# A change to a kernel

A Trainium2 kernel in raw Bass. Each change is traced through the code before it is run; then its result is given, and at the end why.

## The inputs

From the reference program:

~~~python
kernel_name = 'mk_gnn_preln_d1_gnn_r8_57709c'
_drawn_inputs = setup_inputs
def setup_inputs(seed: int=0):
    np.random.seed(seed)
    _w = jnp.asarray
    def _rec_inputs():
        import jax
        import jax.numpy as jnp
        _gk = jax.random.key(seed)
        x = -0.0003713 + 1 * jax.random.normal(jax.random.fold_in(_gk, 1), (12500, 128), jnp.float32)
        src = jax.random.randint(jax.random.fold_in(_gk, 2), (200000,), 0, 12500, jnp.int32)
        dst = jax.random.randint(jax.random.fold_in(_gk, 3), (200000,), 0, 12500, jnp.int32)
        _o = jnp.argsort(dst, stable=True)
        src = src[_o]
        dst = dst[_o]
        return (x, src, dst)
    x, src, dst = _rec_inputs()
    def _L0_gnn_setup():
        import jax, jax.numpy as jnp
        import numpy as np
        N, E, D, H = (12500, 75000, 128, 512)
        key = jax.random.key(seed)
        ks = jax.random.split(key, 9)
        s = 0.05
        return {'z': jax.random.normal(ks[0], (N, D), dtype=jnp.float32), 'edge_index': jax.random.randint(ks[1], (2, E), 0, N, dtype=jnp.int64), 'Wg': jax.random.normal(ks[2], (D, D), dtype=jnp.float32) * s, 'Ws': jax.random.normal(ks[3], (D, D), dtype=jnp.float32) * s, 'bg': jnp.zeros((D,), dtype=jnp.float32), 'W1': jax.random.normal(ks[4], (D, H), dtype=jnp.float32) * s, 'b1': jnp.zeros((H,), dtype=jnp.float32), 'W2': jax.random.normal(ks[5], (H, H), dtype=jnp.float32) * s, 'b2': jnp.zeros((H,), dtype=jnp.float32), 'W3': jax.random.normal(ks[6], (H, D), dtype=jnp.float32) * s, 'b3': jnp.zeros((D,), dtype=jnp.float32)}
    _L0_gnn_all = _L0_gnn_setup()
    _L0_gnn_in = {k: v for k, v in _L0_gnn_all.items() if k in ('Wg', 'Ws', 'bg', 'W1', 'b1', 'W2', 'b2', 'W3', 'b3')}
    del _L0_gnn_all
    return {'x': x, 'src': src, 'dst': dst, 'L0_gnn_Wg': _L0_gnn_in['Wg'], 'L0_gnn_Ws': _L0_gnn_in['Ws'], 'L0_gnn_bg': _L0_gnn_in['bg'], 'L0_gnn_W1': _L0_gnn_in['W1'], 'L0_gnn_b1': _L0_gnn_in['b1'], 'L0_gnn_W2': _L0_gnn_in['W2'], 'L0_gnn_b2': _L0_gnn_in['b2'], 'L0_gnn_W3': _L0_gnn_in['W3'], 'L0_gnn_b3': _L0_gnn_in['b3']}
def setup_inputs(seed=0):
    import zlib
    import numpy as np
    out = dict(_drawn_inputs(seed))
    spreads = {'L0_gnn_bg': (0.0, 0.1),
     'L0_gnn_b1': (0.0, 0.1),
     'L0_gnn_b2': (0.0, 0.1),
     'L0_gnn_b3': (0.0, 0.1)}
    factors = {}
    for name, (base, spread) in spreads.items():
        noise = np.random.default_rng([zlib.crc32(name.encode()), seed]).standard_normal(out[name].shape)
        drawn = base * np.exp(spread * noise) if base else spread * noise
        out[name] = jnp.asarray(drawn.astype(out[name].dtype))
    for name, factor in factors.items():
        out[name] = (out[name] * factor).astype(out[name].dtype)
    return out
~~~

## The kernel

This version passes the check below. Parts that the changes do not touch are left out, as marked.

~~~python
from contextlib import ExitStack
import numpy as np
import concourse.bass as bass
from concourse import mybir
ALU = mybir.AluOpType
ACT = mybir.ActivationFunctionType
AX = mybir.AxisListType
F32 = mybir.dt.float32
F16 = mybir.dt.float16
I32 = mybir.dt.int32
P = 128
ROWS = 16
DVE_ROWS = 2
GT = 8
RG = 8
RING = RG * GT
RW = 258
EARLY_STEPS = 2
BLK = 256
SUB = 128
W = 19
REACH = 21
PB = 31
PERIOD_STEPS = (4, 2, 4) * 6
UT = 36
UCH = 4
CT = UT // UCH
PIECE = 6
WIDEST = 7
WSLOTS = 4
PAIRS_BETWEEN = (1, 1, 2, 1, 1, 2, 1, 2, 1, 1, 2, 1, 1, 2, 1, 2)
ARENA = 29638
SCALE = 1024.0
FAR = 32.0
EPS = 1e-5
def at(eng, sem, value):
    if not isinstance(value, int) or value > 0:
        eng.wait_ge(sem, value)
def wait_alone(eng, sem, value, passed):
    eng.wait_ge(sem, value)
    eng.sem_inc(passed)
def gnn_program(nc, x, src, dst, Wg, Ws, bg, W1, b1, W2, b2, W3, b3, out):
    N, D = x.shape
    E = src.shape[0]
    H = W1.shape[1]
    HC = H // P
    NT = BLK // P
    TILES = -(-E // P)
    BLOCKS = -(-N // BLK)
    SUBS = BLOCKS * NT
    UNITS = BLOCKS - PB
    STEPS = PB * NT
    GROUPS = 2 * STEPS + 1
    CHUNK = P * ROWS
    CHUNKS = N // CHUNK
    REST = N - CHUNKS * CHUNK
    RP, RR = REST // 2, 2
    TC = CHUNKS + 1
    IC = -(-TILES // P)
    STRIP = IC * P
    FULLQ = E // STRIP
    ODD = E % STRIP
    TB = -(-IC // 4)
    PAD_FROM = FULLQ // 32 * 32
    OFF = 2 * N
    MEAN_BUFS = 4
    HI = 8 * CHUNKS + 1
    HG = HI + HI % 2
    PAIRS = -(-HI // 2)
    PIECES = [(a, a + PIECE if a + WIDEST < HI else HI) for a in range(0, HI - 1, PIECE)]
    NP = len(PIECES)
    UT0 = PB * BLK * E // (N * P) - 20
    UC = IC * P - UT0
    assert D == P and ROWS == 2 * GT and UNITS == len(PERIOD_STEPS) and STEPS == EARLY_STEPS + sum(PERIOD_STEPS) and REST <= 2 * P
    assert REST and REST % 2 == 0 and ODD and CHUNKS >= 3 and HI <= P and NP == 2 * WSLOTS and PIECE % 2 == 0
    assert max(hi - lo for lo, hi in PIECES) == WIDEST and PAIRS == 3 + sum(PAIRS_BETWEEN) and len(PAIRS_BETWEEN) == HC * HC
    assert RG == 8 and TILES > 3 * 512 and TILES - 512 * 3 <= 512
    assert 8 * GROUPS - W == 16 * (STEPS - 1) - 16 + REACH
    def window_first(s):
        return 16 * s - 16
    def is_unit(m):
        return m >= PB
    PERIODS, ORDER = [], []
# ... lines 84 to 88 left out
    LAST_UNIT, LAST_POOL = len(ORDER), len(ORDER) + 1
    ORDER += [BLOCKS - 1, PB - 1]
    PLACE = {m: k for k, m in enumerate(ORDER)}
    assert sorted(ORDER) == list(range(BLOCKS))
    with ExitStack() as ctx:
        def sb(name, shape, dt):
            return ctx.enter_context(nc.sbuf_tensor(name, shape, dt))
        def sem(name):
            return ctx.enter_context(nc.semaphore(name))
        table = nc.dram_tensor("h_table", (N, 2 * D), F16, kind="Internal").ap()
        codes_dram = nc.dram_tensor("unit_codes", (HI, P), F16, kind="Internal").ap()
        wg = sb("wg", [P, D], F32)
        ws = sb("ws", [P, D], F32)
        w1 = sb("w1", [P, H], F32)
        w2 = sb("w2", [P, HC, H], F32)
        w3 = sb("w3", [P, HC, D], F32)
        bgc = sb("bgc", [P, 1], F32)
        b1c = sb("b1c", [P, HC], F32)
        b2c = sb("b2c", [P, HC], F32)
        b3c = sb("b3c", [P, 1], F32)
        outT = sb("outT", [P, BLK], F32)
        ident = sb("ident", [P, P], F32)
        ident16 = sb("ident16", [P, P], F16)
        iota = sb("iota", [P, BLK], F32)
        ones32 = sb("ones32", [1, P], F32)
        ones16 = sb("ones16", [P, P], F16)
        ones_col = sb("ones_col", [P, 1], F32)
        threshold = sb("threshold", [P, 1], F32)
        base_tab = sb("base_tab", [P, SUBS], F32)
        first_row = sb("first_row", [1, SUBS], F32)
        iota16 = sb("iota16", [P, P], F16)
        node16 = sb("node16", [P, BLK], F16)
        code_ptr = sb("code_ptr", [P, 2], F32)
        before16 = sb("before16", [P, P], F16)
        eps = sb("eps", [P, 1], F32)
        primed = sb("primed", [P, 1], F32)
        dense = sb("dense", [P, (2 * HC + 3) * BLK + NT * D], F32)
        ring = sb("ring", [P, RING * RW], F16)
        ring_tiles = ring[:].rearrange("p (t w) -> p t w", w=RW)
        STAGED = 2 * IC * P
        stage = ring[:, 0:2 * STAGED].bitcast(I32).rearrange("p (k c e) -> p k c e", k=2, c=IC)
        stage_rows = ring[:, 0:2 * STAGED].bitcast(I32).rearrange("p (k e) -> p k e", k=2)
        stagef = ring[:, RING * RW - 2 * STAGED:].bitcast(F32).rearrange("p (k c e) -> p k c e", k=2, c=IC)
        idx_all = sb("idx_all", [P, IC * P], I32)
        dst_all = sb("dst_all", [P, IC * P], F32)
        idx_by_chunk = idx_all[:].rearrange("p (q c) -> p c q", c=IC)
        dst_by_chunk = dst_all[:].rearrange("p (q c) -> p c q", c=IC)
        begun = sb("begun", [P, 1], F32)
        reach_row = dense[0:1, 2 * GT * P:2 * GT * P + SUBS]
        lead_row = sb("lead_row", [1, SUBS], I32)
        unit_reach = sb("unit_reach", [1, UNITS], F32)
        unit_row = sb("unit_row", [1, UNITS], I32)
        general_idx = sb("general_idx", [P, 1], I32)
        counts = sb("counts", [P, SUBS], F32)
        total = sb("total", [P, 1], F32)
        weight = sb("weight", [P, 2], F32)
        sub_share = sb("sub_share", [P, 2], F32)
        high_part = sb("high_part", [P, 2, D], F32)
        unit_weight = sb("unit_weight", [P, NT], F32)
        unit_share = sb("unit_share", [P, NT], F32)
        unit_high = high_part
        mean_rows = sb("mean_rows", [P, MEAN_BUFS + NT, D], F32)
        group_all = sb("group_all", [P, UC], F16)
        code_all = sb("code_all", [P, UC], F16)
        inside = sb("inside", [P, UT], F32)
        outside = sb("outside", [P, UT], F32)
        earlier_sum = outside
        group16 = sb("group16", [P, 2 * UT], F16)
# ... lines 157 to 160 left out
        general = sb("general", [1, 1], I32)
        xin = sb("xin", [P, CHUNKS * ROWS + RR, D], F32)
        tab = xin[:].bitcast(F16)
        arena = sb("arena", [P, ARENA], F16)
        A_LB = HI * RW
        A_COUNT = A_LB + UT * HG
        A_EARLIER = A_COUNT + UT // 2 * HG
        A_PAY = A_EARLIER + UT * UT
        A_OHR = A_PAY + 2 * UT * HI
        A_W = A_OHR + 2 * CT * P
# ... lines 171 to 182 left out
        assert HG % 2 == 0 and UT % 4 == 0 and HI <= HG
        hval = arena[:, A_OHR:A_OHR + 4 * ROWS * (D + 2)].bitcast(F32).rearrange("p (s r d) -> p s r d", s=2, r=ROWS)
        SPLIT = 2 * UC
        split = [arena[:, k * SPLIT:(k + 1) * SPLIT].bitcast(I32) for k in range(8)]
        norm = arena[:, 0:4 * ROWS * 13].bitcast(F32)
        stats = norm[:, 0:12 * ROWS].rearrange("p (s r k) -> p s r k", s=2, k=6)
        pair_sums = norm[:, 12 * ROWS:16 * ROWS].rearrange("p (s r k) -> p s r k", s=2, k=2)
        apart, variance = (norm[:, k * ROWS:(k + 2) * ROWS].rearrange("p (s r) -> p s r", s=2) for k in (16, 18))
        sdev, scale, shift = (norm[:, k * ROWS:(k + 2) * ROWS].rearrange("p (s r) -> p s r", s=2) for k in (20, 22, 24))
        onehot = sb("onehot", [P, 2, W, P], F16)
        mask = onehot[:].rearrange("p b j w -> p (b j w)")[:, 0:TILES]
        tblk = sb("tblk", [P, 3, NT, 2 * D], F16)
        xblk = sb("xblk", [P, 3, NT, D], F32)
        SLOTS = 3
        h2T = dense[:, 0:HC * BLK].rearrange("p (c n) -> p c n", c=HC)
        h3T = dense[:, HC * BLK:2 * HC * BLK].rearrange("p (c n) -> p c n", c=HC)
        hownT, meanT, h1T = (dense[:, (2 * HC + k) * BLK:(2 * HC + k + 1) * BLK] for k in range(3))
        preT = dense[:, 2 * HC * BLK:(2 * HC + 2) * BLK]
        count = arena[:, 0:2 * BLK].bitcast(F32)
        share = arena[:, 2 * BLK:4 * BLK].bitcast(F32)
        oblk = dense[:, (2 * HC + 3) * BLK:].rearrange("p (t d) -> p t d", t=NT)
        banks = ctx.enter_context(nc.psum_tensor("banks", [P, 8, 512], F32))
        flat_ps = banks[:].rearrange("p b c -> p (b c)")
# ... lines 206 to 224 left out
        first_ps = flat_ps[:, 2 * 512:2 * 512 + TILES]
        begun_ps = banks[0:1, 6, 0:P]
        verdict_ps = banks[0:1, 7, 0:1]
        gen_sum_ps = banks[:, 0, 0:BLK]
# ... lines 229 to 259 left out
        high_ready = sem("high_ready")
        pair_ready = sem("pair_ready")
# ... lines 262 to 331 left out
        def ring_column(slot):
            if isinstance(slot, int):
                return ring[:, slot * RW:slot * RW + 2 * D + 1]
            return ring[:, bass.ds(slot * RW, 2 * D + 1)]
        def window_slot(q, lead, j):
            if q == 0:
                return j
            first = window_first(q) % RING + j
            if first + REACH < RING:
                return lead + first
            if first >= RING:
                return lead + (first - RING)
            return (lead + first) & (RING - 1)
        def chunk_rows(c):
            if c < CHUNKS:
                return P, ROWS, xin[:, c * ROWS:(c + 1) * ROWS]
            return RP, RR, xin[:, CHUNKS * ROWS:CHUNKS * ROWS + RR]
        def dve_rows(c):
            return max(1, DVE_ROWS * chunk_rows(c)[1] // ROWS)
        def table_whole(eng):
            for s in range(2):
                eng.wait_ge(table_in[s], 16 * ((TC + 1 - s) // 2))
        def over_blocks(eng, step):
            step(0, 0)
            with eng.Fori(1, BLOCKS - 1) as m:
                step(m, m)
            step(BLOCKS - 1, BLOCKS - 1)
        def again_over_blocks(eng, step):
            with eng.Fori(0, BLOCKS - 1) as m:
                step(m, m + BLOCKS)
            step(BLOCKS - 1, 2 * BLOCKS - 1)
        def over_all_tiles(eng, m, step):
            step(0, m * TILES + 1)
            with eng.Fori(1, TILES - 1) as t:
                step(t, m * TILES + t + 1)
            step(TILES - 1, (m + 1) * TILES)
        def is_general(eng):
            eng.wait_ge(general_ready, 1)
            return eng.value_load(general[0:1, 0:1], min_val=0, max_val=1) > 0
        def block_rows(m):
            if isinstance(m, int) and m == BLOCKS - 1:
                left = N - m * BLK
                return [(t, min(P, left - t * P)) for t in range(NT) if left > t * P]
            return None
        def width(m):
            return N - m * BLK if isinstance(m, int) and m == BLOCKS - 1 else BLK
        def slot_use(k):
            return k % SLOTS, k // SLOTS + 1
        def mean_of(m):
            if is_unit(m):
                return unit_mean_done, NT * (m - PB + 1), MEAN_BUFS
            return mean_done, NT * (m + 1), m % 2 * NT
        block = ctx.enter_context(nc.Block())
        @block.sync
        def _(sp):
            for c in range(CHUNKS):
                sp.dma_start(xin[:, c * ROWS:(c + 1) * ROWS], x_chunk[c]).then_inc(x_in[c], 16)
            sp.dma_start(xin[0:RP, CHUNKS * ROWS:CHUNKS * ROWS + RR], x_rest).then_inc(x_in[CHUNKS], 16)
            for to, frm in ((wg[:], Wg), (ws[:], Ws), (w1[:], W1),
                            (w2[:], W2.rearrange("(k p) n -> p k n", p=P)),
# ... lines 392 to 396 left out
                sp.dma_start(to, frm, allow_slow_non_contiguous=frm is not W1).then_inc(weights_in, 16)
            for c in range(TC):
                p, rows, _held = chunk_rows(c)
                sp.wait_ge(pair_ready, c + 1)
                sp.dma_start(t_chunk[c] if c < CHUNKS else t_rest, tab[0:p, c * ROWS:c * ROWS + rows]
                             ).then_inc(table_in[c % 2], 16)
            def parts_of(m):
                parts = block_rows(m) or [(0, BLK)]
                return [(t, n, 16 * NT // len(parts)) for t, n in parts]
            def rows(dram, m, t, n):
                if n == BLK:
                    return dram[bass.ds(m * BLK, BLK), :].rearrange("(t p) d -> p t d", t=NT)
                return dram[m * BLK + t * P:m * BLK + t * P + n, :]
            def held(buf, t, n):
                return buf if n == BLK else buf[0:n, t]
            def load_table(m, slot, tsem):
                for t, n, inc in parts_of(m):
                    sp.dma_start(held(tblk[:, slot], t, n), rows(table, m, t, n)).then_inc(tsem, inc)
            def load_x(m, slot, xsem):
                for t, n, inc in parts_of(m):
                    sp.dma_start(held(xblk[:, slot], t, n), rows(x, m, t, n)).then_inc(xsem, inc)
            def store_block(m, k):
                sp.wait_ge(oblk_ready, k + 1)
                for t, n, inc in parts_of(m):
                    sp.dma_start(rows(out, m, t, n), held(oblk, t, n)).then_inc(out_in, inc)
            def load_first(m, slot):
                load_table(m, slot, tblk_in[slot])
                load_x(m, slot, xblk_in[slot])
            def store_and_load(m, k, slot, following):
                if following is not None:
                    sp.wait_ge(pre_turned, k + 1)
                    load_table(following, slot, tblk_in[slot])
                store_block(m, k)
                if following is not None:
                    load_x(following, slot, xblk_in[slot])
            def spread_codes(n):
                sp.wait_ge(qlT_ready, n + 1)
                sp.dma_start(codes_dram, qlT[0:HI]).then_inc(codes_out, 16)
                sp.wait_ge(codes_out, 16 * (n + 1))
                sp.dma_start(codes, codes_dram.rearrange("(o g) w -> o (g w)", o=1).partition_broadcast(P)
                             ).then_inc(codes_in, 16)
            def again(m, k):
                sp.wait_ge(oblk_ready, k)
                load_table(m, 0, gen_tblk_in)
                load_x(m, 0, gen_xblk_in)
                store_block(m, k)
            table_whole(sp)
            def finish_block(k):
                slot, _use = slot_use(k)
                store_and_load(ORDER[k], k, slot, ORDER[k + SLOTS] if k + SLOTS < BLOCKS else None)
# ... lines 447 to 459 left out
            with sp.If(repeat):
                again_over_blocks(sp, again)
                sp.wait_ge(out_in, 2 * 16 * NT * BLOCKS)
        @block.gpsimd
        def _(pool):
            nc.gpsimd.memset(ident[:], 0.0).then_inc(ident_zero, 1)
            pool.wait_ge(ident_zero, 1)
            nc.gpsimd.affine_select(out=ident[:], in_=ident[:], compare_op=ALU.not_equal, fill=1.0, base=0,
                                    pattern=[[-1, P]], channel_multiplier=1).then_inc(ident_ready, 1)
            nc.gpsimd.iota(iota[:], pattern=[[1, BLK]], base=0, channel_multiplier=0,
                           allow_small_or_imprecise_dtypes=True).then_inc(iota_ready, 1)
            pool.wait_ge(ident_ready, 1)
            nc.gpsimd.tensor_copy(ident16[:], ident[:]).then_inc(ident_ready, 1)
            nc.gpsimd.iota(threshold[:], pattern=[[0, 1]], base=0, channel_multiplier=SUB,
                           allow_small_or_imprecise_dtypes=True).then_inc(iota_ready, 1)
            nc.gpsimd.iota(base_tab[:, 0:STEPS], pattern=[[SUB, STEPS]], base=0, channel_multiplier=0,
                           allow_small_or_imprecise_dtypes=True).then_inc(iota_ready, 1)
            nc.gpsimd.iota(base_tab[:, STEPS:SUBS], pattern=[[SUB, SUBS - STEPS]], base=STEPS * SUB - 1, channel_multiplier=0,
                           allow_small_or_imprecise_dtypes=True).then_inc(iota_ready, 1)
            nc.gpsimd.iota(first_row[:], pattern=[[16, SUBS]], base=-15, channel_multiplier=0,
                           allow_small_or_imprecise_dtypes=True).then_inc(iota_ready, 1)
            table_whole(pool)
            pool.wait_ge(turned, 2 * TB)
            pool.wait_ge(idx_turned, TB)
            def gather_group(g):
                for j in range(GT):
                    nc.gpsimd.indirect_dma_start(
                        out=ring_tiles[:, g % RG * GT + j, 0:2 * D], out_offset=None, in_=table,
                        in_offset=bass.IndirectOffsetOnAxis(ap=idx_all[:, g * GT + j:g * GT + j + 1], axis=0),
                    ).then_inc(gathered[g % RG], 16)
            for pair in range(GROUPS // 2):
                if pair >= RG // 2:
                    wait_alone(pool, seg_done, pair - 2, issuing)
                gather_group(2 * pair)
                gather_group(2 * pair + 1)
            wait_alone(pool, seg_done, GROUPS // 2 - 2, issuing)
            gather_group(GROUPS - 1)
            with pool.If(is_general(pool)):
                def gather_tile(t, n):
                    wait_alone(pool, gen_idx_ready, n, issuing)
                    nc.gpsimd.indirect_dma_start(
                        out=ring_tiles[:, 0, 0:2 * D], out_offset=None, in_=table,
                        in_offset=bass.IndirectOffsetOnAxis(ap=general_idx[:, 0:1], axis=0),
                    ).then_inc(gen_gathered, 16)
                with pool.Fori(0, BLOCKS) as m:
                    pool.sem_inc(gen_counting)
                    over_all_tiles(pool, m, gather_tile)
                    wait_alone(pool, gen_seg, (m + 1) * TILES, issuing)
                    pool.inc_swdge_sem([gen_gathered], [16 * TILES], mode="sub")
        @block.tensor
        def _(pe):
# ... lines 511 to 525 left out
            pe.wait_ge(begun_ready, 1)
            nc.tensor.matmul(begun_ps, begun[:], ident[:], start=True, stop=True).then_inc(begun_turned, 1)
            def begin_sums(s):
                at(pe, mean_done, s)
                for g in range(2 * s + 1 if s else 0, 2 * s + 3):
                    pe.wait_ge(gathered[g % RG], 16 * GT * (g // RG + 1))
                pe.wait_ge(onehot_ready, s + 1)
                if s == 0:
                    return None
                return pe.value_load(lead_row[0:1, s:s + 1], min_val=0, max_val=REACH)
            def sum_tiles(s, lead, tiles):
                for j in tiles:
                    mm = nc.tensor.matmul(main_ps[:, 0:2 * D + 1], onehot[:, s % 2, j, :],
                                          ring_column(window_slot(s, lead, j)), start=(j == 0), stop=(j == W - 1))
                    if j == W - 1:
                        mm.then_inc(seg_done, 1)
            def segment(s):
                sum_tiles(s, begin_sums(s), range(W))
            def some(total, of, part):
                return range(total * part // of, total * (part + 1) // of)
            def turn_own(slot):
                for t in range(NT):
                    for half in range(2):
                        mm = nc.tensor.matmul(own_ps[:, t * P:(t + 1) * P], tblk[:, slot, t, half * D:(half + 1) * D],
                                              ident16[:], start=(half == 0), stop=(half == 1))
                return mm
            def turn_rows(k, slot, use, means, mean_count, buf):
                at(pe, pre_ready, k)
                pe.wait_ge(tblk_in[slot], 16 * NT * use)
                turn_own(slot)
                pe.wait_ge(means, mean_count)
                for t in range(NT):
                    mm = nc.tensor.transpose(mean_ps[:, t * P:(t + 1) * P], mean_rows[:, buf + t, :], ident[:])
                mm.then_inc(pre_turned, 1)
            def turn(k):
                slot, use = slot_use(k)
                turn_rows(k, slot, use, *mean_of(ORDER[k]))
            def carry_groups(n):
                pe.wait_ge(group_count_ready, n + 1)
                at(pe, oblk_ready, PLACE[PERIODS[n - 1][1][0]] if n else 0)
                for t in range(UT // 4):
                    mm = nc.tensor.matmul(carry_ps, before16[:], group_count[:, t, 0:HI], start=(t == 0), stop=(t == UT // 4 - 1))
                mm.then_inc(carry_done, 1)
            def place_chunk(n, c):
                if c == 0:
                    at(pe, pair_taken, PAIRS * n)
                pe.wait_ge(oh_rank_ready, UCH * n + c + 1)
                for t in range(CT):
                    mm = nc.tensor.matmul(q_ps, oh_rank[:, c % 2, t],
                                          oh_pay[:, c * CT + t].rearrange("p k g -> p (k g)"),
                                          start=(c == 0 and t == 0), stop=(c == UCH - 1 and t == CT - 1))
                mm.then_inc(q_done, 1)
            def turn_codes(n):
                pe.wait_ge(q_ready, n + 1)
                nc.tensor.transpose(qT_ps, q_sb[:], ident[:]).then_inc(qT_done, 1)
# ... lines 581 to 613 left out
            def layer1(m, k, again=False):
                w = width(m)
                pe.wait_ge(pre_ready, k + 1)
                nc.tensor.matmul(l1_ps[:, 0:w], ws[:], hownT[:, 0:w], start=True, stop=False)
                if again:
                    pe.wait_ge(gen_mean_ready, k - BLOCKS + 1)
                nc.tensor.matmul(l1_ps[:, 0:w], wg[:], meanT[:, 0:w], start=False, stop=True).then_inc(l1_done, 1)
            def layer2(m, k, beside=None):
                w = width(m)
                pe.wait_ge(h1_ready, k + 1)
                for c in range(HC):
                    if c == 0:
                        at(pe, outT_ready, k)
                    mm = nc.tensor.matmul(l2_ps[c][:, 0:w], w1[:, c * P:(c + 1) * P], h1T[:, 0:w],
                                          start=True, stop=True)
                    if c % 2:
                        mm.then_inc(l2_done, 1)
                    if beside:
                        beside(c)
# ... lines 633 to 646 left out
            def layer4(k, beside=None):
                for q in range(HC):
                    if q in (0, HC - 1):
                        pe.wait_ge(h3_ready, HC * k + (HC if q else HC - 1))
                    mm = nc.tensor.matmul(outT_ps, w3[:, q], h3T[:, q], start=(q == 0), stop=(q == HC - 1))
                    if q == HC - 1:
                        mm.then_inc(outT_done, 1)
                    if beside:
                        beside(q)
            def turn_out(k, carried=0):
                pe.wait_ge(outT_ready, k + 1)
                at(pe, oblk_ready, k)
                at(pe, carry_taken, carried)
                for t in range(NT):
                    mm = nc.tensor.transpose(out_ps[:, t], outT[:, t * P:(t + 1) * P], ident[:])
                mm.then_inc(l4_done, 1)
            def general_sums(m):
                wait_alone(pe, gen_counting, m + 1, pe_passed)
                def sum_tile(t, n):
                    first = isinstance(t, int) and t == 0
                    last = isinstance(t, int) and t == TILES - 1
                    pe.wait_ge(gen_gathered, 16 * (t + 1))
                    pe.wait_ge(gen_onehot, n)
                    to_nodes = onehot[:, 0, 0:NT, :].rearrange("p t w -> p (t w)")
                    for half in range(2):
                        nc.tensor.matmul(gen_sum_ps, ring_tiles[:, 0, half * D:(half + 1) * D], to_nodes,
                                         start=(first and half == 0), stop=(last and half == 1))
                    nc.tensor.matmul(gen_count_ps, ones16[:], to_nodes, start=first, stop=last
                                     ).then_inc(gen_seg, 1)
                over_all_tiles(pe, m, sum_tile)
            def dense_block(m, k):
                pe.wait_ge(pre_ready, k)
                pe.wait_ge(gen_tblk_in, 16 * NT * (k - BLOCKS + 1))
                turn_own(0).then_inc(pre_turned, 1)
                layer1(m, k, True)
                layer2(m, k)
                layer3(m, k)
                layer4(k)
                turn_out(k)
            def first_layers(m, k):
                layer1(m, k)
                layer2(m, k)
            def last_layers(m, k):
                layer3(m, k)
                layer4(k)
            def layers_and_segment(k, following, step, carried=0):
                lead = begin_sums(step)
                layer4(k, lambda q: sum_tiles(step, lead, [q]))
                sum_tiles(step, lead, range(HC, 12))
                turn_out(k, carried)
                layer2(following, k + 1, lambda c: sum_tiles(step, lead, range(12 + 2 * c, min(14 + 2 * c, W))))
# ... lines 698 to 706 left out
                def beside_first(slot):
                    sum_tiles(steps[0], lead, range(min(2 * slot, W), min(2 * slot + 2, W)))
                    if slot == 9 and not last:
                        carry_groups(n + 1)
                    if slot == HC * HC - 1 and n:
                        turn(k + 1)
                    pr = 3 + sum(PAIRS_BETWEEN[:slot])
                    gather_pairs(n, range(pr, pr + PAIRS_BETWEEN[slot]))
# ... lines 715 to 745 left out
                    def beside_third(slot):
                        nonlocal lead
                        if slot == 3:
                            lead = begin_sums(steps[3])
                        if slot >= 4:
                            sum_tiles(steps[3], lead, some(W, 12, slot - 4))
# ... lines 752 to 754 left out
                    def beside_short(slot):
                        if slot == 9:
                            place_chunk(n + 1, 0)
                            place_chunk(n + 1, 1)
# ... lines 759 to 800 left out
        def _(act):
# ... lines 802 to 806 left out
            def norm_sdev(c):
                s = c % 2
                p, rows, _held = chunk_rows(c)
                act.wait_ge(moments_done, c + 1)
                nc.scalar.activation(sdev[0:p, s, 0:rows], variance[0:p, s, 0:rows], ACT.Sqrt,
                                     bias=eps[0:p, 0:1], scale=1 / (D * SCALE ** 2)).then_inc(sdev_ready, 1)
            def norm_scale(c):
# ... lines 814 to 824 left out
                nc.scalar.activation(tab[0:p, c * ROWS:c * ROWS + rows, 0:D], hval[0:p, s, 0:rows, 0:D], ACT.Relu
                                     ).then_inc(high_ready, 1)
            def cast_stage():
                for k, s in enumerate((src_in, dst_in)):
                    act.wait_ge(s, 32)
                    nc.scalar.copy(stagef[:, k], stage[:, k]).then_inc(stage_cast, 1)
            def take_dst():
                for q in range(TB):
                    n = min(4, IC - 4 * q)
                    act.wait_ge(turned, TB + q + 1)
                    nc.scalar.copy(dst_by_chunk[:, 4 * q:4 * q + n],
                                   turn_ps[TB + q][:, 0:n * P].rearrange("p (c q) -> p c q", c=n)).then_inc(dst_turned, 1)
                act.wait_ge(dst_turned, TB)
# ... lines 838 to 851 left out
            def take_rows(k):
                act.wait_ge(pre_turned, k + 1)
                nc.scalar.mul(preT, pre_ps, 1 / SCALE).then_inc(pre_ready, 1)
            def take_own(k):
                act.wait_ge(pre_turned, k + 1)
                nc.scalar.mul(hownT, own_ps, 1 / SCALE).then_inc(pre_ready, 1)
            def after_layer1(m, k):
                w = width(m)
                act.wait_ge(l1_done, k + 1)
                nc.scalar.activation(h1T[:, 0:w], l1_ps[:, 0:w], ACT.Relu, bias=bgc[:, 0:1]).then_inc(h1_ready, 1)
            def after_layer2(m, k):
                w = width(m)
                for c in range(HC):
                    if c % 2 == 0:
                        act.wait_ge(l2_done, HC // 2 * k + c // 2 + 1)
                    nc.scalar.activation(h2T[:, c, 0:w], l2_ps[c][:, 0:w], ACT.Tanh, bias=b1c[:, c:c + 1]
                                         ).then_inc(h2_ready, 1)
            def after_layer3(m, k, cs=range(HC)):
                w = width(m)
                for c in cs:
                    act.wait_ge(l3_done, HC * k + c + 1)
                    nc.scalar.activation(h3T[:, c, 0:w], l3_ps[c][:, 0:w], ACT.Tanh, bias=b2c[:, c:c + 1]
                                         ).then_inc(h3_ready, 1)
            def take_out(k):
                act.wait_ge(outT_done, k + 1)
                at(act, l4_done, k)
                nc.scalar.activation(outT[:], outT_ps, ACT.Identity, bias=b3c[:, 0:1]).then_inc(outT_ready, 1)
            def first_layers(m, k):
                take_rows(k)
                after_layer1(m, k)
                after_layer2(m, k)
            def take_pairs(n, pairs):
                for pr in pairs:
                    act.wait_ge(pair_done, PAIRS * n + pr + 1)
                    if pr == 0:
                        at(act, sum_done, NP * n)
                    wide_of = min(2, HI - 2 * pr)
                    nc.scalar.copy(unit_msgs[:, 2 * pr:2 * pr + wide_of, 0:2 * D],
                                   unit_ps[pr % 2][:, 0:wide_of * 2 * D].rearrange("p (g d) -> p g d", d=2 * D)
                                   ).then_inc(pair_taken, 1)
            def take_carry(n):
                act.wait_ge(carry_done, n + 1)
                at(act, picked_ready, 2 * n)
                nc.scalar.copy(carry16[:, 0:HI], carry_ps).then_inc(carry_taken, 1)
            def take_q(n):
                act.wait_ge(q_done, UCH * (n + 1))
                at(act, qd_held, n)
                nc.scalar.copy(q_sb[:, 0:2 * HI], q_ps).then_inc(q_ready, 1)
            def take_codes(n):
                act.wait_ge(qT_done, n + 1)
                at(act, codes_out, 16 * n)
                nc.scalar.copy(qlT[:], qT_ps).then_inc(qlT_ready, 1)
# ... lines 904 to 960 left out
            def again(m, k):
                take_own(k)
                after_layer1(m, k)
                after_layer2(m, k)
                after_layer3(m, k)
                take_out(k)
# ... lines 967 to 969 left out
        def _(dve):
# ... lines 971 to 977 left out
            def norm_stats(c):
                s = c % 2
                p, rows, held = chunk_rows(c)
                dve.wait_ge(x_in[c], 16)
                for r in range(rows):
                    ins = nc.vector.bn_stats(stats[0:p, s, r], held[0:p, r])
                ins.then_inc(stats_done, 1)
                dve.wait_ge(stats_done, c + 1)
                halves = [stats[0:p, s, 0:rows, k:k + 2] for k in (1, 4)]
                nc.vector.tensor_tensor(pair_sums[0:p, s, 0:rows], halves[0], halves[1], ALU.add)
                nc.vector.tensor_tensor(apart[0:p, s, 0:rows], halves[0][:, :, 0], halves[1][:, :, 0], ALU.subtract
                                        ).then_inc(spread_done, 1)
                dve.wait_ge(spread_done, 2 * c + 1)
                nc.vector.scalar_tensor_tensor(out=variance[0:p, s, 0:rows], in0=apart[0:p, s, 0:rows], scalar=D / 4.0,
                                               in1=apart[0:p, s, 0:rows], op0=ALU.mult, op1=ALU.mult).then_inc(spread_done, 1)
                dve.wait_ge(spread_done, 2 * c + 2)
                nc.vector.tensor_tensor(variance[0:p, s, 0:rows], variance[0:p, s, 0:rows], pair_sums[0:p, s, 0:rows, 1], ALU.add
                                        ).then_inc(moments_done, 1)
            def norm_shift(c):
                s = c % 2
                p, rows, held = chunk_rows(c)
                dve.wait_ge(sdev_ready, c + 1)
                nc.vector.reciprocal(scale[0:p, s, 0:rows], sdev[0:p, s, 0:rows]).then_inc(scale_done, 1)
                dve.wait_ge(scale_done, c + 1)
                nc.vector.scalar_tensor_tensor(out=shift[0:p, s, 0:rows], in0=pair_sums[0:p, s, 0:rows, 0],
                                               scalar=-0.5, in1=scale[0:p, s, 0:rows],
                                               op0=ALU.mult, op1=ALU.mult).then_inc(shift_ready, 1)
                dve.wait_ge(shift_ready, c + 1)
                for r in range(dve_rows(c)):
                    ins = nc.vector.tensor_scalar(hval[0:p, s, r, 0:D], held[0:p, r], scale[0:p, s, r:r + 1],
                                                  shift[0:p, s, r:r + 1], ALU.mult, ALU.add)
                ins.then_inc(dve_scaled, 1)
            def norm_low(c):
                s = c % 2
                p, rows, _held = chunk_rows(c)
                dve.wait_ge(high_ready, c + 1)
                nc.vector.scalar_tensor_tensor(out=tab[0:p, c * ROWS:c * ROWS + rows, D:2 * D],
                                               in0=hval[0:p, s, 0:rows, 0:D],
                                               scalar=0.0, in1=tab[0:p, c * ROWS:c * ROWS + rows, 0:D],
                                               op0=ALU.max, op1=ALU.subtract).then_inc(pair_ready, 1)
            def take_idx():
                for q in range(TB):
                    n = min(4, IC - 4 * q)
                    dve.wait_ge(turned, q + 1)
                    nc.vector.tensor_copy(idx_by_chunk[:, 4 * q:4 * q + n],
                                          turn_ps[q][:, 0:n * P].rearrange("p (c q) -> p c q", c=n)).then_inc(idx_turned, 1)
                dve.wait_ge(idx_turned, TB)
            def count_ring():
                dve.wait_ge(turned, 2 * TB)
                nc.vector.memset(ring_tiles[:, :, 2 * D:2 * D + 1], 1.0)
            def make_bases():
                dve.wait_ge(iota_ready, 5)
                nc.vector.tensor_copy(iota16[:], iota[:, 0:P])
                nc.vector.tensor_scalar(node16[:], iota[:], 1.0, None, ALU.add)
                nc.vector.tensor_scalar(code_ptr[:, 0:1], threshold[:], 1.0 / SUB, 1.0, ALU.mult, ALU.add
                                        ).then_inc(base_made, 1)
                dve.wait_ge(base_made, 1)
                nc.vector.tensor_scalar(code_ptr[:, 1:2], code_ptr[:, 0:1], float(P), None, ALU.add)
                nc.vector.memset(group16[:, 0:UT], -1.0)
                nc.vector.memset(carry16[:], 0.0)
                nc.vector.tensor_scalar(before16[:], node16[:, 0:P], code_ptr[:, 0:1], None, ALU.is_gt
                                        ).then_inc(base_made, 1)
                dve.wait_ge(base_made, 2)
            def take_windows():
                dve.wait_ge(first_spread, 1)
                dve.wait_ge(iota_ready, 5)
                nc.vector.tensor_scalar(mask, first_ps, threshold[:, 0:1], None, ALU.is_lt).then_inc(mask_ready, 1)
                dve.wait_ge(mask_ready, 1)
                nc.vector.tensor_reduce(begun[:], mask, AX.X, ALU.add).then_inc(begun_ready, 1)
            def take_leads():
                dve.wait_ge(begun_turned, 1)
                nc.vector.tensor_tensor(reach_row, begun_ps[:, 0:SUBS], first_row[:], ALU.subtract
                                        ).then_inc(reach_ready, 1)
                nc.vector.tensor_scalar(unit_reach[:], begun_ps[:, STEPS:SUBS:NT], float(1 + UT0), 0.0,
                                        ALU.subtract, ALU.max).then_inc(reach_ready, 1)
                dve.wait_ge(reach_ready, 2)
                nc.vector.tensor_scalar(unit_row[:], unit_reach[:], float(UC - UT), None, ALU.min
                                        ).then_inc(lead_ready, 1)
                nc.vector.tensor_scalar(lead_row[:], reach_row, 0.0, float(REACH), ALU.max, ALU.min
                                        ).then_inc(lead_ready, 1)
                dve.wait_ge(lead_ready, 2)
                read_unit_lead(0)
            def split_sources():
                sources = idx_all[:, UT0:UT0 + UC]
                high, row, late, half, tenth, odd, part, code = split
                nc.vector.tensor_scalar(high, sources, 11, 3, ALU.logical_shift_right, ALU.logical_shift_left)
                nc.vector.tensor_scalar(row, sources, 15, 1, ALU.bitwise_and, ALU.logical_shift_right)
                nc.vector.tensor_scalar(late, sources, CHUNKS * CHUNK, 0, ALU.subtract, ALU.max)
                nc.vector.tensor_scalar(odd, sources, 1, 7, ALU.bitwise_and, ALU.logical_shift_left)
                nc.vector.tensor_scalar(part, sources, 4, P - 1, ALU.logical_shift_right, ALU.bitwise_and
# ... lines 1068 to 1074 left out
                nc.vector.tensor_scalar(group_all[:], high, HI - 1, None, ALU.min)
                nc.vector.tensor_tensor(row, half, tenth, ALU.subtract).then_inc(split_done, 1)
                dve.wait_ge(split_done, 3)
                nc.vector.scalar_tensor_tensor(out=code_all[:], in0=code, scalar=1.0, in1=row, op0=ALU.add, op1=ALU.add
                                               ).then_inc(split_done, 1)
                dve.wait_ge(split_done, 4)
            def spread_onehot(s, dsts):
                b = s % 2
                held = rel_ps[:, b]
                at(dve, onehot_ready, s - 1)
                nc.vector.tensor_scalar(held, dsts, base_tab[:, s:s + 1], None, ALU.subtract).then_inc(rel_held, 1)
                dve.wait_ge(rel_held, s + 1)
                nc.vector.tensor_tensor(onehot[:, b], iota16[:].unsqueeze(1).to_broadcast([P, W, P]),
                                        held.unsqueeze(2).to_broadcast([P, W, P]), ALU.is_equal
                                        ).then_inc(onehot_ready, 1)
            leads, unit_leads = {}, {}
            def read_lead(s):
                leads[s] = dve.value_load(lead_row[0:1, s:s + 1], min_val=0, max_val=REACH)
            def read_unit_lead(n):
                unit_leads[n] = dve.value_load(unit_row[0:1, n:n + 1], min_val=0, max_val=UC - UT)
            def make_onehot(s):
                spread_onehot(s, dst_all[:, bass.ds(leads[s] + window_first(s), W)] if s else dst_all[:, 0:W])
                if s + 1 < STEPS:
                    read_lead(s + 1)
            def finish(s):
# ... lines 1100 to 1102 left out
                nc.vector.tensor_copy(counts[:, s:s + 1], number)
                nc.vector.tensor_scalar(weight[:, b:b + 1], number, 1.0, None, ALU.max
                                        ).then_inc(weight_ready, 1)
                dve.wait_ge(weight_ready, s + 1)
# ... lines 1107 to 1115 left out
            def place_edges(n):
                lead = unit_leads[n]
                at(dve, wide_ready, 2 * NP * (n - 1) + WSLOTS)
                at(dve, oh_rank_ready, UCH * n)
                nc.vector.tensor_copy(place_ps[:, 1], code_all[:, bass.ds(lead, UT)])
                nc.vector.tensor_scalar(place_ps[:, 2], dst_all[:, bass.ds(lead + UT0, UT)],
                                        base_tab[:, (n + PB) * NT:(n + PB) * NT + 1], -FAR, ALU.subtract, ALU.max
                                        ).then_inc(unit_placed, 1)
                dve.wait_ge(unit_placed, 4 * n + 1)
                nc.vector.tensor_scalar(inside[:], place_ps[:, 2], 1.0, float(BLK), ALU.max, ALU.min
                                        ).then_inc(unit_placed, 1)
                dve.wait_ge(unit_placed, 4 * n + 2)
                nc.vector.scalar_tensor_tensor(out=outside[:], in0=place_ps[:, 2], scalar=float(BLK) + FAR, in1=inside[:],
                                               op0=ALU.min, op1=ALU.subtract).then_inc(unit_placed, 1)
                dve.wait_ge(unit_placed, 4 * n + 3)
                nc.vector.scalar_tensor_tensor(out=group_of, in0=outside[:], scalar=512.0,
# ... lines 1132 to 1139 left out
            def count_groups(n):
                half, quarter = UT // 2, UT // 4
                at(dve, carry_done, n)
                nc.vector.tensor_tensor(group_count, hits[:, 0:half], hits[:, half:UT], ALU.add).then_inc(halves_counted, 1)
                dve.wait_ge(halves_counted, n + 1)
                nc.vector.tensor_tensor(group_count[:, 0:quarter], group_count[:, 0:quarter], group_count[:, quarter:half], ALU.add
                                        ).then_inc(group_count_ready, 1)
# ... lines 1147 to 1160 left out
            def load_edges(n):
                at(dve, wide_ready, 2 * NP * (n - 1) + NP)
                for k in range(2):
                    ins = nc.vector.tensor_tensor(oh_pay[:, :, k], hits[:, :, 0:HI],
                                                  place_ps[:, 1 + k].unsqueeze(2).to_broadcast([P, UT, HI]), ALU.mult)
                ins.then_inc(oh_pay_ready, 1)
                dve.wait_ge(oh_pay_ready, n + 1)
# ... lines 1168 to 1180 left out
            def spread_ranks(n, chunks):
                for c in chunks:
                    at(dve, q_done, UCH * n + max(c - 1, 0))
                    nc.vector.tensor_tensor(oh_rank[:, c % 2], iota16[:].unsqueeze(1).to_broadcast([P, CT, P]),
                                            rank_ps[:, c * CT:(c + 1) * CT].unsqueeze(2).to_broadcast([P, CT, P]),
                                            ALU.is_equal).then_inc(oh_rank_ready, 1)
            def take_wide(n, p):
                if p < WSLOTS:
                    at(dve, sum_done, NP * (n - 1) + WSLOTS + p + 1)
                elif p < NP + WSLOTS:
                    dve.wait_ge(pair_done, PAIRS * n + -(-PIECES[p - WSLOTS][1] // 2))
                else:
                    dve.wait_ge(sum_done, NP * n + p - WSLOTS - NP + 1)
            def match_codes(n, pieces):
                for p in pieces:
                    lo, hi = PIECES[p]
                    if p == 0:
                        dve.wait_ge(codes_in, 16 * (n + 1))
                    take_wide(n, p)
                    for j in range(2):
                        ins = nc.vector.tensor_scalar(wide_l[:, p % WSLOTS, 0:hi - lo, j, :],
                                                      codes[:, lo * P:hi * P].rearrange("p (g w) -> p g w", w=P),
                                                      code_ptr[:, j:j + 1], None, ALU.is_equal)
                    ins.then_inc(wide_ready, 1)
            def match_nodes(n, pieces):
                for p in pieces:
                    lo, hi = PIECES[p]
                    take_wide(n, NP + p)
                    for g in range(lo, hi):
                        ins = nc.vector.tensor_scalar(wide[:, (NP + p) % WSLOTS, g - lo], node16[:], qd[:, g:g + 1], None,
                                                      ALU.is_equal)
                    ins.then_inc(wide_ready, 1)
            def take_nodes(n):
                dve.wait_ge(q_ready, n + 1)
                at(dve, wide_ready, 2 * NP * n)
                nc.vector.tensor_copy(qd[:], q_sb[:, HI:2 * HI]).then_inc(qd_held, 1)
                dve.wait_ge(qd_held, n + 1)
# ... lines 1218 to 1235 left out
            def mean(m, k, total, number):
                w = width(m)
                nc.vector.tensor_scalar(count[:, 0:w], number[:, 0:w], 1.0, SCALE, ALU.max, ALU.mult
                                        ).then_inc(count_ready, 1)
                dve.wait_ge(count_ready, m + 1)
                nc.vector.reciprocal(share[:, 0:w], count[:, 0:w]).then_inc(share_ready, 1)
                dve.wait_ge(share_ready, m + 1)
                nc.vector.tensor_tensor(meanT[:, 0:w], total[:, 0:w], share[:, 0:w], ALU.mult
                                        ).then_inc(gen_mean_ready, 1)
            def residual(k):
                slot, use = slot_use(k)
                dve.wait_ge(xblk_in[slot], 16 * NT * use)
                add_residual(k, slot)
            def add_residual(k, slot):
                dve.wait_ge(l4_done, k + 1)
                at(dve, out_in, 16 * NT * k)
                nc.vector.tensor_tensor(oblk[:], out_ps, xblk[:, slot], ALU.add).then_inc(oblk_ready, 1)
            def step(s):
                finish(s)
                if s + 2 < STEPS:
                    make_onehot(s + 2)
# ... lines 1257 to 1294 left out
                    step(steps[3])
                    residual(PLACE[blocks[-1]])
                else:
                    spread_ranks(n + 1, range(2, UCH))
                    residual(PLACE[blocks[-1]])
                    match_nodes(n, [2, 3])
                match_nodes(n, [4, 5, 6, 7])
                take_nodes(n + 1)
                match_codes(n + 1, range(WSLOTS - 1))
                finish_unit(n)
                match_codes(n + 1, [WSLOTS - 1])
            norm_stats(0)
            norm_shift(0)
            for c in range(TC):
                if c < TC - 1:
                    norm_stats(c + 1)
                if c:
                    norm_shift(c)
                    norm_low(c - 1)
                if c == TC - 3:
                    take_idx()
            norm_low(TC - 1)
            make_bases()
            take_windows()
            count_ring()
            split_sources()
            take_leads()
            nc.vector.memset(unit_msgs[:, :, 2 * D:2 * D + 1], 1.0).then_inc(base_made, 1)
            nc.vector.tensor_copy(iota_ps, iota[:, 0:HG]).then_inc(base_made, 1)
            dve.wait_ge(base_made, 4)
            place_edges(0)
            count_groups(0)
            count_earlier(0)
            make_onehot(0)
            load_edges(0)
            rank_edges(0)
            spread_ranks(0, range(UCH))
            make_onehot(1)
            take_nodes(0)
            match_codes(0, range(WSLOTS))
# ... lines 1335 to 1346 left out
            with dve.If(is_general(dve)):
                def spread_tile(t, n):
                    nc.vector.tensor_copy(general_idx[:, 0:1], idx_all[:, bass.ds(t, 1)]).then_inc(gen_idx_ready, 1)
                    nc.vector.tensor_scalar(onehot[:, 0, 0:NT, :].rearrange("p t w -> p (t w)"), iota[:],
                                            dst_all[:, bass.ds(t, 1)], None, ALU.is_equal
                                            ).then_inc(gen_onehot, 1)
                    wait_alone(dve, gen_seg, n, dve_passed)
                def general_block(m, k):
                    over_all_tiles(dve, m, spread_tile)
                    mean(m, k, gen_sum_ps, gen_count_ps)
                    dve.wait_ge(gen_onehot, (m + 1) * TILES)
                    nc.vector.tensor_scalar(dst_all[:], dst_all[:], float(BLK), None, ALU.subtract
                                            ).then_inc(gen_moved, 1)
                    dve.wait_ge(gen_moved, m + 1)
                    dve.wait_ge(gen_xblk_in, 16 * NT * (m + 1))
                    add_residual(k, 0)
                again_over_blocks(dve, general_block)
_INS = ['x', 'src', 'dst', 'L0_gnn_Wg', 'L0_gnn_Ws', 'L0_gnn_bg', 'L0_gnn_W1', 'L0_gnn_b1',
        'L0_gnn_W2', 'L0_gnn_b2', 'L0_gnn_W3', 'L0_gnn_b3']
def kernel(**inputs):
# ... lines 1367 to 1370 left out
    for name in _INS:
        a = np.ascontiguousarray(inputs[name])
        arrays[f"in_{name}_dram"] = a
        args.append(nc.dram_tensor(f"in_{name}_dram", a.shape, mybir.dt.from_np(a.dtype), kind="ExternalInput").ap())
    args.append(nc.dram_tensor("out_0_dram", tuple(inputs['x'].shape), F32, kind="ExternalOutput").ap())
# ... lines 1376 to 1379 left out
~~~

## The check

Each version is built for the chip and then run in the instruction-level simulator with its race detector on. The run must end, and the outputs must be finite and agree with the reference within bounds. A version can fail by a data race, a semaphore race, a deadlock, NaN or inf, wrong values, a read of memory that it has not written, or a refusal by the build. The simulator fills memory that was never written with NaN and refuses most reads of bytes that still belong to an earlier tile. The race detector takes semaphore waits and drains, with what follows from them, as order. Queue order serves between TensorE's matmuls and transposes, except in the row-tile case below; on another engine it does not order a compute instruction's write after an earlier compute instruction's read, whatever the distance. It also counts as data races, when nothing orders them, two engines on one PSUM bank and 32-partition quadrant, reads included; two matmuls from different row tiles of one tiling mode into one bank and quadrant; and two Pool instructions in which different Q7 cores both read or both write the same 16 partitions, the cores being counted from each operand's start partition. A wait on an engine's compute instruction covers its earlier compute instructions. Most reads of SBUF or PSUM bytes last written under another tensor's name are refused, padding included.

## Change 1, to the kernel above

~~~diff
--- before.py
+++ after.py
@@ -478,6 +478,16 @@
                            allow_small_or_imprecise_dtypes=True).then_inc(iota_ready, 1)
             nc.gpsimd.iota(first_row[:], pattern=[[16, SUBS]], base=-15, channel_multiplier=0,
                            allow_small_or_imprecise_dtypes=True).then_inc(iota_ready, 1)
+            def norm_low(c):
+                s = c % 2
+                p, rows, _held = chunk_rows(c)
+                pool.wait_ge(high_ready, c + 1)
+                nc.gpsimd.scalar_tensor_tensor(out=tab[0:p, c * ROWS:c * ROWS + rows, D:2 * D],
+                                               in0=hval[0:p, s, 0:rows, 0:D],
+                                               scalar=0.0, in1=tab[0:p, c * ROWS:c * ROWS + rows, 0:D],
+                                               op0=ALU.max, op1=ALU.subtract).then_inc(pair_ready, 1)
+            for c in range(TC):
+                norm_low(c)
             table_whole(pool)
             pool.wait_ge(turned, 2 * TB)
             pool.wait_ge(idx_turned, TB)
@@ -1003,18 +1013,11 @@
                                                scalar=-0.5, in1=scale[0:p, s, 0:rows],
                                                op0=ALU.mult, op1=ALU.mult).then_inc(shift_ready, 1)
                 dve.wait_ge(shift_ready, c + 1)
+                at(dve, pair_ready, c - 1)
                 for r in range(dve_rows(c)):
                     ins = nc.vector.tensor_scalar(hval[0:p, s, r, 0:D], held[0:p, r], scale[0:p, s, r:r + 1],
                                                   shift[0:p, s, r:r + 1], ALU.mult, ALU.add)
                 ins.then_inc(dve_scaled, 1)
-            def norm_low(c):
-                s = c % 2
-                p, rows, _held = chunk_rows(c)
-                dve.wait_ge(high_ready, c + 1)
-                nc.vector.scalar_tensor_tensor(out=tab[0:p, c * ROWS:c * ROWS + rows, D:2 * D],
-                                               in0=hval[0:p, s, 0:rows, 0:D],
-                                               scalar=0.0, in1=tab[0:p, c * ROWS:c * ROWS + rows, 0:D],
-                                               op0=ALU.max, op1=ALU.subtract).then_inc(pair_ready, 1)
             def take_idx():
                 for q in range(TB):
                     n = min(4, IC - 4 * q)
@@ -1310,10 +1313,8 @@
                     norm_stats(c + 1)
                 if c:
                     norm_shift(c)
-                    norm_low(c - 1)
                 if c == TC - 3:
                     take_idx()
-            norm_low(TC - 1)
             make_bases()
             take_windows()
             count_ring()
~~~

### Trace

1. The hunks in order.
 - Hunk 1, Pool: adds `norm_low(c)` for c = 0..TC-1, after the iotas and before `table_whole(pool)`. It reads `hval` and the low half of each `tab` row, writes the high half, waits `high_ready` and increments `pair_ready`.
 - Hunk 2, Vector: adds `at(dve, pair_ready, c - 1)` in `norm_shift`, between the `shift_ready` wait and the `hval` writes; `norm_low` is removed.
 - Hunk 3, Vector: both calls of `norm_low` go.

2. Sizes. N=12500 gives CHUNKS=6, REST=212, RP=106, TC=7, HI=49 and HG=50. E=200000 gives TILES=1563, IC=13, UT0=972 and UC=692. In fp16 columns of `arena`: A_LB=12642, A_COUNT=14442, A_EARLIER=15342, A_PAY=16638, A_OHR=20166. Thus `hval` is 20166..28486, with slots of 4160.

3. Is the operation legal on Pool? All operands are SBUF, with no PSUM operand. The Trainium skill bars Pool only from PSUM here; whether this opcode exists there it does not say. Every operand starts at partition 0, so each Q7 core keeps its own 16 partitions.

4. Are `norm_low`'s inputs finished? `high_ready` comes from the Relu that writes `tab[..., 0:D]` from all rows of `hval`. The wait `pool.wait_ge(high_ready, c + 1)` covers that engine's earlier work; the Vector rows of `hval` must have reached the Relu through `dve_scaled`, whose wait is in left-out lines of `norm_scale` and is unchanged. That also covers the x reads whose bytes the high half of `tab` replaces.

5. Can the new waits cycle? For c=0 and c=1, `at` emits nothing. At c=2, Vector needs `norm_low(0)`, hence Relu(0), which needs only `norm_shift(0)`. At c=6 it needs `norm_low(4)`, hence Relu(4). Before the change Vector already waited for Relu(4), in trip 5. Pool's identity and iotas precede its loop, so no cycle appears. `pair_ready` has one incrementing engine, and Sync waits c+1 in order.

6. Does Vector's own reuse of `hval` stay ordered? `norm_shift(2)` writes slot 0 after `pair_ready`>=1, meaning `norm_low(0)` has finished reading. `norm_shift(6)` waits for 5, covering `norm_low(4)`. The added line closes this for Vector's rows.

7. What of the remaining rows? `DVE_ROWS` is 2 of 16; `dve_rows(c)` leaves rows 2..15 to ScalarE in `norm_scale`. Its lines are left out, but those rows must be written after `shift`, and so after `shift_ready`>=c+1. Before the change, Vector issued `norm_low(c-2)` in trip c-1 and `norm_shift(c)` in trip c. A wait on `shift_ready` therefore covered the old read of that slot.

8. After the change, `shift_ready`'s increment for c=2 precedes `at(dve, pair_ready, 1)`. It carries no order from Pool's `norm_low(0)`. At c=4 it carries `pair_ready`>=2 from trip 3, which is `norm_low(1)`, not `norm_low(2)`. Unless a left-out line waits on `pair_ready` or `dve_scaled` before the ScalarE writes, rows 2..15 of slot 0 are written while Pool may still read them. The old code needed no such line, and the diff adds none on ScalarE.

9. Does anything later reuse `hval`'s bytes? `split` ends at 8*1384=11072, clear of it. A_W = A_OHR + 2*CT*P puts the rank one-hot at 20166..22470, inside slot 0. `norm_low(6)` reads rows 0 and 1 of slot 0, columns 20166..20682. `spread_ranks(0, range(UCH))` writes `oh_rank[:, 0]`, which A_OHR's name and size place there.

10. Which wait puts that write after `norm_low(6)`? Vector's last `pair_ready` wait is for 5, reaching `norm_low(4)`. `iota_ready` 5 predates Pool's loop. `begun_turned` comes from PE's printed work on `begun`. In `spread_ranks(0)`, `at(dve, q_done, 0)` emits nothing for chunks 0 and 1. No printed wait orders it. A carry wait inside left-out `rank_edges` could bring order only if PE had summed gathered rows first, which cannot be seen. The old code had this read on Vector, followed by Vector's own waits.

11. Other consumers: Sync's store waits `pair_ready` c+1, and gathers wait `table_whole(pool)`. Values are unchanged on an orderly schedule.

12. Forecast: the leading fault is ScalarE overwriting `hval` under Pool's read, because `shift_ready` no longer includes `norm_low(c-2)`. Second is `oh_rank` over the last chunk's `hval`. Both are missing write-after-read order, and hidden lines could close either. A data race is the likely first failure.

Verdict before the run: it fails with a data race (chance of passing: 27 in 100).

### Result

The version was refused by the build.

~~~text
ValueError: I-465: Engine Pool is invalid for TensorScalarPtr instruction. Must be DVE. A scalar_tensor_tensor runs only on the Vector engine (DVE), and the compiler refuses the program. Use nc.vector.scalar_tensor_tensor
  line 1377, in kernel: gnn_program(nc, *args)
  line 463, in gnn_program: @block.gpsimd
  line 490, in _: norm_low(c)
  line 485, in norm_low: nc.gpsimd.scalar_tensor_tensor(out=tab[0:p, c * ROWS:c * ROWS + rows, D:2 * D],
~~~

## Trying a fix

The message refuses the added `nc.gpsimd.scalar_tensor_tensor(...)` in Pool's `norm_low`: its TensorScalarPtr form must be on DVE. Change 1 moved that opcode, and step 3 had left its legality open. The repair can supply max, then subtract, as two Pool instructions with a wait between them. Max may overwrite `hval`, since `high_ready` follows Relu's read. The moved work also carried order. The `pair_ready` wait belongs before the reciprocal: there it protects reuse of `scale` and `shift`, and passes `norm_low(c-2)` on through `shift_ready` to ScalarE's likely wait. After the loop Vector has lost its wait for `high_ready` 7; `split` reuses `norm`'s columns 0..832, and `oh_rank` lies over `hval`. A wait for `pair_ready` TC restores that order.

~~~diff
--- before.py
+++ after.py
@@ -260,4 +260,5 @@
         high_ready = sem("high_ready")
         pair_ready = sem("pair_ready")
+        low_clamped = sem("low_clamped")
         table_in = [sem(f"table_in{s}") for s in range(2)]
         issuing = sem("issuing")
@@ -483,8 +484,10 @@
                 p, rows, _held = chunk_rows(c)
                 pool.wait_ge(high_ready, c + 1)
-                nc.gpsimd.scalar_tensor_tensor(out=tab[0:p, c * ROWS:c * ROWS + rows, D:2 * D],
-                                               in0=hval[0:p, s, 0:rows, 0:D],
-                                               scalar=0.0, in1=tab[0:p, c * ROWS:c * ROWS + rows, 0:D],
-                                               op0=ALU.max, op1=ALU.subtract).then_inc(pair_ready, 1)
+                nc.gpsimd.tensor_scalar(hval[0:p, s, 0:rows, 0:D], hval[0:p, s, 0:rows, 0:D], 0.0, None, ALU.max
+                                        ).then_inc(low_clamped, 1)
+                pool.wait_ge(low_clamped, c + 1)
+                nc.gpsimd.tensor_tensor(tab[0:p, c * ROWS:c * ROWS + rows, D:2 * D], hval[0:p, s, 0:rows, 0:D],
+                                        tab[0:p, c * ROWS:c * ROWS + rows, 0:D], ALU.subtract
+                                        ).then_inc(pair_ready, 1)
             for c in range(TC):
                 norm_low(c)
@@ -1007,4 +1010,5 @@
                 s = c % 2
                 p, rows, held = chunk_rows(c)
+                at(dve, pair_ready, c - 1)
                 dve.wait_ge(sdev_ready, c + 1)
                 nc.vector.reciprocal(scale[0:p, s, 0:rows], sdev[0:p, s, 0:rows]).then_inc(scale_done, 1)
@@ -1014,5 +1018,4 @@
                                                op0=ALU.mult, op1=ALU.mult).then_inc(shift_ready, 1)
                 dve.wait_ge(shift_ready, c + 1)
-                at(dve, pair_ready, c - 1)
                 for r in range(dve_rows(c)):
                     ins = nc.vector.tensor_scalar(hval[0:p, s, r, 0:D], held[0:p, r], scale[0:p, s, r:r + 1],
@@ -1316,4 +1319,5 @@
                 if c == TC - 3:
                     take_idx()
+            dve.wait_ge(pair_ready, TC)
             make_bases()
             take_windows()
~~~

Pool keeps the work in two simpler instructions, with the clamp finished before the subtraction. The earlier wait orders both engines' reuse of a slot, and the last wait orders every later arena reuse. Neither can cycle, since Pool needs only `high_ready`, which Vector awaited before. The risks are that Pool's `tensor_scalar` is refused too, that mixed fp32 and fp16 inputs are not accepted, or that one more semaphore is too many. All seem smaller than the chance of success. Chance of passing: 80 in 100.

The patched version passed the check.

The run confirms that the check accepts `tensor_scalar` and `tensor_tensor` on Pool with these dtypes; the patched version was not run on a chip. The patch cures the fault and keeps the change's aim. "Pool needs only `high_ready`" is inexact: its loop also waits for its own `low_clamped`. That `oh_rank` lies over `hval`, and that ScalarE waits for `shift_ready` before it writes its rows of `hval`, rest on left-out lines. No run tested either `pair_ready` wait alone. The last could likely stand just before `split_sources()`, leaving `make_bases()` and `take_windows()` free to overlap Pool, provided that `carry16`, whose definition is left out and which `make_bases()` writes, does not lie in `arena`.

## Why change 1 failed

The deciding rule comes from the build's message: a `scalar_tensor_tensor` runs on the Vector engine alone, wherever its operands lie. Before the change `norm_low` was issued there, so the rule was met. The same placement made Vector wait for `high_ready` before its later writes to the slots of `hval`, `scale` and `shift`, and before `split_sources()`.

On a chip. The build refuses this version, so no program exists and nothing reaches a chip.

The trace in hindsight. Step 3 went wrong. It asked "Is the operation legal on Pool?", checked only the memory and start partition of the operands, and left the opcode open. That open question should have stood first in step 12, because a build refusal precedes any race. Step 12's "A data race is the likely first failure" was therefore wrong, and the verdict named the wrong fault. The printed code gave a hint: every printed `scalar_tensor_tensor` of the passing kernel is on `nc.vector`, while Pool's printed compute calls are `memset`, `affine_select`, `iota` and `tensor_copy`.

The races of steps 8 and 10 were not run, and left-out lines could have closed either. The patched version orders both places: the `pair_ready` wait now precedes the increment of `shift_ready`, and Vector waits for `pair_ready` TC before its later arena writes. The trace also left untraced that `split` lies over `norm`'s columns 0..832, after Vector had lost its wait for `high_ready` 7; step 9 compared `split` with `hval` alone.

Step 2's sizes recount correctly for the printed lines, and step 5's finding of no cycle stands.

To carry over. When a change moves an instruction to another engine, settle first whether that engine accepts that very opcode, scalar_tensor_tensor being Vector-only here; operands in a legal memory do not answer it, and an unanswered question there outranks a possible race. Then find which waits the moved instruction carried for the engine it left.
